# A change to a kernel

A Trainium2 kernel in raw Bass. Each change is traced through the code before it is run; then its result is given, and at the end why.

## The inputs

From the reference program:

~~~python
kernel_name = 'mk_gps_d1_gnn_r8_805a0c'
~~~

The reference program's inputs, by name, type and shape:

~~~text
x: float32 [6250, 256]
src: int32 [100000]
dst: int32 [100000]
edge_attr_4: float32 [100000, 4]
edge_attr_8: float32 [100000, 8]
L0_gnn_w1_s: float32 [64, 64]
L0_gnn_w1_v: float32 [64, 64]
L0_gnn_wsc_s: float32 [64, 64]
L0_gnn_wsc_v: float32 [64, 64]
L0_gnn_w2_s: float32 [128, 64]
L0_gnn_w2_v: float32 [128, 64]
L0_gnn_fc_w1: float32 [8, 64]
L0_gnn_fc_w2: float32 [64, 64]
L0_gnn_fc_w3: float32 [64, 256]
L0_gnn_g_s: float32 [64]
L0_gnn_g_v: float32 [64]
L0_mix_Wq: float32 [256, 256]
L0_mix_Wk: float32 [256, 256]
L0_mix_Wv: float32 [256, 256]
L0_mix_Wm: float32 [256, 256]
L0_mix_W1: float32 [512, 512]
L0_mix_W2: float32 [512, 256]
L0_mix_g1: float32 [256]
L0_mix_b1: float32 [256]
L0_mix_g2: float32 [256]
L0_mix_b2: float32 [256]
L0_ffn_gate_w: float32 [256, 8]
L0_ffn_gate_b: float32 [8]
L0_ffn_w1: float32 [8, 256, 1024]
L0_ffn_b1: float32 [8, 1024]
L0_ffn_w2: float32 [8, 1024, 256]
L0_ffn_b2: float32 [8, 256]
~~~

## The kernel

This version passes the check below. Parts that the changes do not touch are left out, as marked.

~~~python
from contextlib import ExitStack
import concourse.bass as bass
from concourse import mybir
F32 = mybir.dt.float32
I32 = mybir.dt.int32
U32 = mybir.dt.uint32
BF16 = mybir.dt.bfloat16
ALU = mybir.AluOpType
ACT = mybir.ActivationFunctionType
AX = mybir.AxisListType.X
P = 128
MUL = 64
# ... lines 13 to 15 left out
LEAD = 4
G = 16
# ... lines 18 to 20 left out
class Signal:
    def __init__(self, sem, unit=1, lead=0):
        self.sem, self.unit, self.lead = sem, unit, lead
    def credit(self, eng):
        eng.sem_inc(self.sem, self.lead * self.unit)
    def of(self, n):
        return (n + (self.lead + 1)) * self.unit
def wait(eng, signal, n):
    eng.wait_ge(signal.sem, signal.of(n))
class Kernel:
    pass
def program(nc, t, out):
    N, D = t["x"].shape
# ... lines 34 to 40 left out
    CH = 4
    TILES = 16 * -(-((E + NT * P) // P + 2) // 16)
    assert NT == NB and NT % 2 == 1 and 0 < ELAST < GP
    with ExitStack() as ctx:
# ... lines 45 to 47 left out
        k.N, k.D, k.E, k.NT, k.LAST, k.NB, k.ELAST = N, D, E, NT, LAST, NB, ELAST
# ... lines 49 to 62 left out
        k.rec = dram(k, "rec", [(TILES + NT + 3) // CH * CH * P, k.RW], F32)
# ... lines 64 to 102 left out
def edge_weights(k, c):
    D, DUOS = k.D, G // 2
    def sb(name, shape):
        return c.enter_context(k.nc.sbuf_tensor(name, shape, F32))
    k.fc1, k.fc2, k.fc3r = sb("fc1", [P, DUOS, P]), sb("fc2", [P, P]), sb("fc3r", [P, D])
    k.wm, k.w1, k.w2 = sb("wm", [P, 2, D]), sb("w1", [P, 4, 2 * D]), sb("w2", [P, 4, D])
    k.g1, k.b1, k.g2, k.b2 = sb("g1", [P, 2]), sb("b1", [P, 2]), sb("g2", [P, D]), sb("b2", [P, D])
def load_edge_weights(k, eng, done):
    t, D, DUOS = k.t, k.D, G // 2
    loads = []
    for q in range(DUOS):
# ... lines 114 to 128 left out
    for to, of in ((k.g1, "L0_mix_g1"), (k.b1, "L0_mix_b1")):
        for ch in range(2):
            loads.append((to[:, ch:ch + 1], t[of][ch * P:(ch + 1) * P].rearrange("(p a) -> p a", a=1)))
    for to, of in ((k.g2, "L0_mix_g2"), (k.b2, "L0_mix_b2")):
        loads.append((to[:, :], t[of].partition_broadcast(P)))
    for to, of in loads:
        eng.dma_start(to, of).then_inc(done, 16)
    return len(loads)
def expert_weights(k, c):
    M = k.FF // P
    def sb(name, shape):
        return c.enter_context(k.nc.sbuf_tensor("x_" + name, shape, F32))
# ... lines 141 to 152 left out
    for to, of in loads:
# ... lines 154 to 174 left out
def stage_nodes(k):
    nc, t, NT, D, N, LAST = k.nc, k.t, k.NT, k.D, k.N, k.LAST
    ELAST, GP, RW, TILES, CH = k.ELAST, k.GP, k.RW, k.TILES, k.CH
# ... lines 178 to 180 left out
    with ExitStack() as c:
        def sb(name, shape, dt=F32):
            return c.enter_context(nc.sbuf_tensor("n_" + name, shape, dt))
        def bank(name):
            return c.enter_context(nc.psum_tensor("n_" + name, [P, 512], F32))
        def sem(name):
            return new_sem(k, c, "n_" + name)
# ... lines 188 to 207 left out
        before = sb("before", [P, P])
# ... lines 209 to 222 left out
        ind_ready, picked, ranked = Signal(sem("ind_ready")), Signal(sem("picked"), lead=LEAD), Signal(sem("ranked"))
        memsets, x_zeroed, rooted, statd, meant = (sem(s) for s in (
            "memsets", "x_zeroed", "rooted", "statd", "meant"))
        xp_ready = Signal(sem("xp_ready"), lead=LEAD)
        xT_done = Signal(sem("xT_done"), lead=LEAD)
        xt_ready = Signal(sem("xt_ready"), lead=LEAD)
        prod_k = Signal(sem("prod_k"), lead=LEAD)
        prod_v = Signal(sem("prod_v"), lead=LEAD)
        prod_q = Signal(sem("prod_q"), lead=LEAD)
        prod_y = Signal(sem("prod_y"), lead=LEAD)
        k_low, k_exp, k_feat = (Signal(sem(s), lead=LEAD) for s in ("k_low", "k_exp", "k_feat"))
        q_low, q_exp, q_feat = (Signal(sem(s), lead=LEAD) for s in ("q_low", "q_exp", "q_feat"))
        v_copied = Signal(sem("v_copied"), lead=LEAD)
        y_copied = Signal(sem("y_copied"), lead=LEAD)
        kv_added = Signal(sem("kv_added"), lead=LEAD)
        xt_stored = [Signal(sem(f"xt_stored{j}"), 16, lead=1) for j in range(2)]
        stored = [Signal(sem(f"stored{j}"), 48, lead=1) for j in range(2)]
# ... lines 240 to 255 left out
        with nc.Block() as block:
            @block.sync
            def _(sp):
# ... lines 259 to 283 left out
                for x in stored + xt_stored:
                    x.credit(sp)
                spots = k.rec.rearrange("(n q) w -> n (q w)", q=CH)
# ... lines 287 to 336 left out
            def _(dve):
                for s in (xt_ready, k_low, k_feat, q_low, q_feat, picked):
                    s.credit(dve)
# ... lines 340 to 414 left out
                def places():
# ... lines 416 to 446 left out
                    last = k.BANKS - 1
                    for to, h, mask in ((petab[:, :, 0:4], 0, last), (petab[:, :, 4:8], 1, last), (acttab[:, :, 0:4], 2, last), (acttab[:, :, 4:8], 3, 63)):
# ... lines 449 to 470 left out
            def _(act):
                for s in (xp_ready, k_exp, q_exp, v_copied, y_copied):
                    s.credit(act)
# ... lines 474 to 491 left out
                def norm(n, j):
                    act.wait_ge(xT_done.sem, xT_done.of(n - 2))
                    a = acc[:, bass.ds(n, 1), :].rearrange("p a d -> p (a d)")
                    scale, bias = rstd[:, bass.ds(n, 1)], shift[:, bass.ds(n, 1)]
                    nc.scalar.activation(xp[:, j, 0:MUL], a[:, 0:MUL], ACT.Identity, scale=scale, bias=bias)
                    nc.scalar.activation(xp[:, j, MUL:D].rearrange("p (d u) -> p d u", d=3),
                                         a[:, MUL:D].rearrange("p (u d) -> p d u", d=3),
                                         ACT.Identity, scale=scale, bias=bias).then_inc(xp_ready.sem, 1)
                def tile(n, j, turn, ahead):
# ... lines 501 to 510 left out
                    nc.scalar.copy(vf[:, j, :, 0:P], pV[:, 0:D].rearrange("p (c v) -> p c v", c=2)).then_inc(v_copied.sem, 1)
                    wait(act, prod_y, n)
                    act.wait_ge(stored[j].sem, stored[j].of(turn - 1))
                    nc.scalar.activation(ysc[:, j, :, :].rearrange("p m (c v) -> p c m v", c=2),
                                         pY[:, :].rearrange("p (c m v) -> p c m v", c=2, m=2), ACT.Copy, scale=MUL ** -0.5).then_inc(y_copied.sem, 1)
# ... lines 516 to 518 left out
            @block.tensor
            def _(pe):
                for s in (xT_done, prod_k, prod_v, prod_q, prod_y, kv_added):
                    s.credit(pe)
                pe.wait_ge(memsets, 3)
                pe.wait_ge(w_in, 16 * 12)
                pe.wait_ge(w1_in, 16 * 8)
                nc.tensor.matmul(pKV[:, 0:2 * (P + 1)], zer[:, 0:P], zer[:, 0:2 * (P + 1)], start=True, stop=True)
                pe.wait_ge(count_ready, 1)
                nc.tensor.matmul(pR[:, 0:NT], k.ones[:, :], count[:, :], start=True, stop=True)
                nc.tensor.matmul(pR[:, 64:64 + NT], before[:, :], count[:, :], start=True, stop=True).then_inc(totalled, 1)
                def transpose(n, j):
                    wait(pe, xp_ready, n)
                    pe.wait_ge(xt_ready.sem, xt_ready.of(n - 2))
                    for ch in range(2):
                        m = nc.tensor.transpose(pT[j][:, ch * P:(ch + 1) * P], xp[:, j, ch * P:(ch + 1) * P], ident[:, :])
                    m.then_inc(xT_done.sem, 1)
                def add_kv(n, j, rows):
                    wait(pe, k_feat, n)
                    wait(pe, v_copied, n)
                    for ch in range(2):
                        m = nc.tensor.matmul(pKV[:, ch * (P + 1):(ch + 1) * (P + 1)], kf[0:rows, j, ch * P:(ch + 1) * P],
                                             vf[0:rows, j, ch, :], start=False, stop=True, skip_group_check=True)
                    m.then_inc(kv_added.sem, 1)
                def tile(n, j, turn, ahead):
                    if ahead >= 1:
                        transpose(n + 1, 1 - j)
                    wait(pe, xt_ready, n)
                    pe.wait_ge(k_feat.sem, k_feat.of(n - 1))
                    for ch in range(2):
                        m = nc.tensor.matmul(pK[:, 0:D], xt[:, j, ch, :], wk[:, ch, :], start=ch == 0, stop=ch == 1)
                    m.then_inc(prod_k.sem, 1)
                    pe.wait_ge(q_feat.sem, q_feat.of(n - 1))
                    for m_ in range(2):
                        for ch in range(2):
                            m = nc.tensor.matmul(pQ[:, m_ * P:(m_ + 1) * P], wq[:, ch, m_ * P:(m_ + 1) * P], xt[:, j, ch, :],
                                                 start=ch == 0, stop=ch == 1)
                    m.then_inc(prod_q.sem, 1)
                    if not (isinstance(n, int) and n == 0):
                        add_kv(n - 1, 1 - j, P)
                    for ch in range(2):
                        m = nc.tensor.matmul(pV[:, 0:D], xt[:, j, ch, :], wv[:, ch, :], start=ch == 0, stop=ch == 1)
                    m.then_inc(prod_v.sem, 1)
                    pe.wait_ge(y_copied.sem, y_copied.of(n - 1))
                    for ch in range(2):
                        m = nc.tensor.matmul(pY[:, ch * D:(ch + 1) * D], xt[:, j, ch, :],
                                             wg[:, ch, :, :].rearrange("p m v -> p (m v)"), start=True, stop=True)
                    m.then_inc(prod_y.sem, 1)
                transpose(0, 0)
                tiles(pe, tile)
                add_kv(NT - 1, 0, LAST)
        clear_semaphores(k)
def stage_records(k):
    nc, NB, N, D, GP, RW = k.nc, k.NB, k.N, k.D, k.GP, k.RW
    DUOS = G // 2
    AHEAD = 2
    BINS = k.NT
    with ExitStack() as c:
        def sb(name, shape, dt=F32):
            return c.enter_context(nc.sbuf_tensor("e_" + name, shape, dt))
        def bank(name):
            return c.enter_context(nc.psum_tensor("e_" + name, [P, 512], F32))
        def sem(name):
            return new_sem(k, c, "e_" + name)
        attr = sb("attr", [P, 2, P])
        place, shb, keyb = sb("place", [P, 2, G], I32), sb("shb", [P, 2, G, 4]), sb("keyb", [P, 2, G, 2])
        dstb = sb("dstb", [P, 2, G], I32)
        fc1, fc2, fc3, fc3r = k.fc1, k.fc2, sb("fc3", [P, D]), k.fc3r
        attrT, h1, h2 = sb("attrT", [P, P]), sb("h1", [P, DUOS * P]), sb("h2", [P, 2, DUOS * P])
        rec = sb("rec", [P, 2, G, RW])
        node, bin_ = sb("node", [P, 2, G, P], BF16), sb("bin", [P, 2, G, BINS], BF16)
        iota_b, zero_b = sb("iota_b", [P, P], BF16), sb("zero_b", [P, P], BF16)
        pH, pD = bank("pH"), bank("pD")
        pW = [c.enter_context(nc.psum_tensor(f"e_pW{i}", [P, 2, 512], F32)) for i in range(2)]
        mix = Mix(k, c, pH)
        FIRST = 4
        consts, fc_ready, paced = sem("consts"), sem("fc_ready"), sem("paced")
        attr_ready = Signal(sem("attr_ready"))
        attr_turned, attrT_ready, up = Signal(sem("attr_turned")), Signal(sem("attrT_ready")), Signal(sem("up"))
        up_silu = Signal(sem("up_silu"), lead=LEAD)
# ... lines 599 to 604 stand in the diff
        ZW = 8 * -(-k.NEXP * k.CAP * k.W // (P * NB * 8))
        zeros, zeros_in = sb("zeros", [P, ZW]), sem("zeros_in")
        def over_blocks(eng, body):
            for b in range(FIRST):
                body(b, b % 2, b // 2, False, dict(pair=b // 2 - 1, turn=b >= 1, mlp=b >= 2, done=False))
            with eng.Fori(0, (NB - 3 - FIRST) // 2) as i:
                for j in range(2):
                    body(i * 2 + (j + FIRST), j, i + FIRST // 2, False, dict(pair=i + (FIRST // 2 - 1)))
            for b in range(NB - 3, NB):
                body(b, b % 2, b // 2, b == NB - 1, dict(pair=b // 2 - 1))
        def mix_tail(eng, step):
            for b in range(NB, NB + 4):
                seq = dict(seq=min(b, NB + 1)) if step != mix.pe else {}
                for d in range(DUOS):
                    step(eng, b, b % 2, d, b // 2 - 1, attend=False, turn=b == NB, mlp=b < NB + 3, done=b % 2 == 0, **seq)
        def duo_ahead(b, j, d):
            return (b, j, d + AHEAD) if d + AHEAD < DUOS else (b + 1, 1 - j, d + AHEAD - DUOS)
        def duo_of(b, d):
            return b * DUOS + d
        with nc.Block() as block:
            @block.sync
            def _(sp):
                sp.wait_ge(consts, 1)
                rows = k.NEXP * k.CAP
                flat = k.buf[0:rows].rearrange("r d -> (r d)").rearrange("(p w) -> p w", p=P)
                mix.load_q(sp, 0)
                mix.load_q(sp, 1)
                with sp.Fori(0, NB // 2 - 1) as i:
                    for j in range(2):
                        mix.load_q(sp, i * 2 + (j + 2))
                        if j == 0:
                            mix.load_x(sp, i, i * 2, True)
                        sp.dma_start(flat[:, bass.ds(i * (2 * ZW) + j * ZW, ZW)], zeros[:, :]).then_inc(zeros_in, 16)
                mix.load_q(sp, NB - 1)
                mix.load_x(sp, NB // 2 - 1, NB - 3, True)
                mix.load_x(sp, NB // 2, NB - 1, False)
                for b in range(NB - 3, NB - 1):
                    sp.dma_start(flat[:, b * ZW:(b + 1) * ZW], zeros[:, :]).then_inc(zeros_in, 16)
                sp.dma_start(flat[:, (NB - 1) * ZW:], zeros[:, 0:flat.shape[1] - (NB - 1) * ZW]).then_inc(zeros_in, 16)
                sp.wait_ge(zeros_in, 16 * NB)
            @block.gpsimd
            def _(pool):
                nc.gpsimd.memset(zeros[:, :], 0.0).then_inc(consts, 1)
                nc.gpsimd.memset(rec[:, :, :, D + 5:RW], 0.0).then_inc(consts, 1)
                nc.gpsimd.memset(zero_b[:, :], 0.0).then_inc(consts, 1)
                def body(b, j, own, last, mixing):
                    for d in range(DUOS):
# ... lines 652 to 657 stand in the diff
                                                    rec[:, j, g, :], None).then_inc(sent[j].sem, 16)
                over_blocks(pool, body)
                pool.wait_ge(sent[0].sem, sent[0].of(NB // 2))
                pool.wait_ge(sent[1].sem, sent[1].of(NB // 2 - 1))
            @block.scalar
            def _(act):
                for s in (rec_ready, up_silu):
                    s.credit(act)
                mix.credit_act(act)
                def silu(to, of, scale, n):
                    wait(act, up, n)
                    nc.scalar.activation(to, of, ACT.Silu, scale=scale).then_inc(up_silu.sem, 1)
                def prep(b, j, step):
                    if step == 0:
                        wait(act, attr_turned, b)
                        nc.scalar.copy(attrT[:, :], pH[:, 0:P]).then_inc(attrT_ready.sem, 1)
                    elif step in (1, 2):
                        h = step - 1
                        silu(h1[:, h * 512:(h + 1) * 512], pH[:, :], 8 ** -0.5, b * 4 + h)
                    elif step in (3, 4):
                        h = step - 3
                        silu(h2[:, j, h * 512:(h + 1) * 512], pH[:, :], 0.125, b * 4 + 2 + h)
                def scaled(b, j, d):
                    n = duo_of(b, d)
# ... lines 682 to 690 stand in the diff
                            scaled(*duo_ahead(b, j, d))
                        mix.act(act, b, j, d, **mixing)
                        if not last and 1 <= d < 6:
                            prep(b + 1, 1 - j, d - 1)
                act.wait_ge(fc_ready, 1)
                for s in range(5):
                    prep(0, 0, s)
                for d in range(AHEAD):
                    scaled(0, 0, d)
                over_blocks(act, body)
                mix_tail(act, mix.act)
# ... lines 702 to 707 stand in the diff
                dve.wait_ge(fc_ready, 1)
                dve.wait_ge(consts, 3)
                def mark(b, j, own):
                    if not (isinstance(b, int) and b < 2):
                        dve.wait_ge(sent[j].sem, sent[j].of(own - 1))
                    nc.vector.tensor_copy(place[:, j, :], k.rows[:, bass.ds(b * G, G)])
                    nc.vector.tensor_copy(shb[:, j].rearrange("p g f -> p (g f)"), k.sh[:, bass.ds(b * (4 * G), 4 * G)])
                    nc.vector.tensor_copy(dstb[:, j, :], k.dst[:, bass.ds(b * G, G)])
                    nc.vector.tensor_copy(keyb[:, j].rearrange("p g f -> p (g f)"), k.keys[:, bass.ds(b * (2 * G), 2 * G)]).then_inc(fetched.sem, 1)
                    wait(dve, fetched, b)
                    nc.vector.tensor_scalar_mul(rec[:, j, :, D], keyb[:, j, :, 0], -1.0)
                    nc.vector.tensor_copy(rec[:, j, :, D + 1].bitcast(I32), dstb[:, j, :])
                    nc.vector.tensor_copy(rec[:, j, :, D + 2:D + 5], shb[:, j, :, 1:4]).then_inc(marked.sem, 1)
                def codes(b, j, h):
                    if not (isinstance(b, int) and b < 2):
                        wait(dve, counted, duo_of(b - 2, 4 * h + 3))
                    g = slice(h * G // 2, (h + 1) * G // 2)
                    for to, wide, f in ((node, P, 0), (bin_, BINS, 1)):
# ... lines 726 to 731 stand in the diff
                fetch_attr(1, 1)
# ... lines 733 to 740 stand in the diff
                            codes(b + 1, 1 - j, d // 2 - 2)
                        if d == 5 and not (isinstance(b, int) and b + 2 >= NB):
                            wait(dve, attr_turned, b)
                            fetch_attr(b + 2, j)
                        mix.dve(dve, b, j, d, **mixing)
                over_blocks(dve, body)
                mix_tail(dve, mix.dve)
                dve.wait_ge(binned, 1)
                nc.vector.tensor_copy(k.deg[:, :], pD[:, 0:BINS])
            @block.tensor
            def _(pe):
                for s in (w_done, counted):
                    s.credit(pe)
                mix.credit_pe(pe)
                pe.wait_ge(fc_ready, 1)
                pe.wait_ge(consts, 3)
                nc.tensor.matmul(pD[:, 0:BINS], zero_b[:, :], zero_b[:, 0:BINS], start=True, stop=True)
                def prep(b, j, step):
                    if step == 0:
                        wait(pe, attr_ready, b)
                        pe.wait_ge(up_silu.sem, up_silu.of(b * 4 - 1))
                        pe.wait_ge(mix.turned_ready.sem, mix.turned_ready.of(b - 2))
                        nc.tensor.transpose(pH[:, 0:P], attr[:, j, :], k.ident[:, :]).then_inc(attr_turned.sem, 1)
                    elif step in (1, 2):
                        h = step - 1
                        if h == 0:
                            wait(pe, attrT_ready, b)
                        pe.wait_ge(up_silu.sem, up_silu.of(b * 4 + h - 1))
                        for q in range(4):
                            m = nc.tensor.matmul(pH[:, q * P:(q + 1) * P], fc1[:, 4 * h + q, :], attrT[:, :], start=True, stop=True)
                        m.then_inc(up.sem, 1)
                    elif step in (3, 4):
                        h = step - 3
                        wait(pe, up_silu, b * 4 + h + 1)
                        nc.tensor.matmul(pH[:, :], fc2[:, :], h1[:, h * 512:(h + 1) * 512], start=True, stop=True).then_inc(up.sem, 1)
                def weights(b, j, d):
                    n = duo_of(b, d)
# ... lines 778 to 783 stand in the diff
                    m.then_inc(w_done.sem, 1)
                def degrees(b, j, d):
                    if d % 4 == 0:
                        wait(pe, coded, b * 2 + d // 4)
                    for g in (2 * d, 2 * d + 1):
                        m = nc.tensor.matmul(pD[:, 0:BINS], node[:, j, g, :], bin_[:, j, g, :], start=False, stop=True, skip_group_check=True)
                    m.then_inc(counted.sem, 1)
                def body(b, j, own, last, mixing):
                    for d in range(DUOS):
                        if not last or d + AHEAD < DUOS:
                            weights(*duo_ahead(b, j, d))
                        if not last and 1 <= d < 6:
                            prep(b + 1, 1 - j, d - 1)
                        degrees(b, j, d)
                        mix.pe(pe, b, j, d, pre=(up_silu, (b if last else b + 1) * 4 + 3), **mixing)
                for s in range(5):
                    prep(0, 0, s)
                for d in range(AHEAD):
                    weights(0, 0, d)
                over_blocks(pe, body)
                wait(pe, counted, NB * DUOS - 1)
                pe.sem_inc(binned, 1)
                mix_tail(pe, mix.pe)
        clear_semaphores(k)
def stage_sums(k):
    nc, D, RW, TILES = k.nc, k.D, k.RW, k.TILES
    CH = k.CH
    ROUND = 16
    ROUNDS = TILES // ROUND
    CHUNKS, DUOS = ROUND // CH, ROUND // 2
    BANKS = k.BANKS
    MOST = (BANKS - 1) * CNT
    with ExitStack() as c:
        def sb(name, shape, dt=F32):
            return c.enter_context(nc.sbuf_tensor("s_" + name, shape, dt))
        def sem(name):
            return new_sem(k, c, "s_" + name)
        w, y = sb("w", [P, CHUNKS, CH, RW]), sb("y", [P, YSLOTS, D])
        eq = sb("eq", [P, 4, 2, P])
        ev = sb("ev", [P, 2, 2, 3, MUL])
        msg = sb("msg", [P, 4, 2, 9, MUL])
        zero_b = sb("zero_b", [P, P], BF16)
        zeros = zero_b[:, 0:1].to_broadcast([P, CNT])
        tabs = sb("tabs", [64, TILES * 2], I32)
        pO = c.enter_context(nc.psum_tensor("s_pO", [P, BANKS * CNT], F32))
        paced, zeroed, tabs_in, cleared = sem("paced"), sem("zeroed"), sem("tabs_in"), sem("cleared")
        s = lambda name, unit=1: Signal(sem(name), unit, lead=2 * LEAD)
        w_in = [Signal(sem(f"w_in{i}"), 16) for i in range(CHUNKS)]
        y_in = [Signal(sem(f"y_in{i}"), 16) for i in range(YSLOTS)]
        apart, eq_ready = s("apart"), s("eq_ready")
        ev_ready, te_ready, ev2_ready, ev3_ready = s("ev_ready"), s("te_ready"), s("ev2_ready"), s("ev3_ready")
        msg_ready = s("msg_ready")
        summed, kept = s("summed"), s("kept")
        def values(engine, row, col, most):
            return nc.values_load_multi_w_load_instructions(
                tabs[row:row + 1, bass.ds(col, CH)], engines=[engine], min_val=0, max_val=most,
                skip_runtime_bounds_check_because="the table is made on the chip")[1]
        def rounds(eng, body):
            with eng.Fori(0, ROUNDS - 1) as i:
                body(i, False)
            body(ROUNDS - 1, True)
        with nc.Block() as block:
            @block.sync
            def _(sp):
                sp.dma_start(tabs[0:1, :], k.petab.rearrange("(a b) -> a b", a=1)).then_inc(tabs_in, 16)
                sp.dma_start(tabs[32:33, :], k.acttab.rearrange("(a b) -> a b", a=1)).then_inc(tabs_in, 16)
                chunked = k.rec.rearrange("(n q) w -> n (q w)", q=CH)
                def load(i, c_):
                    n = i * CHUNKS + c_
                    sp.dma_start(w[:, c_].rearrange("p q w -> p (q w)"), chunked[bass.ds(n * P, P), :]).then_inc(w_in[c_].sem, 16)
                for c_ in range(CHUNKS):
                    load(0, c_)
                with sp.Fori(0, ROUNDS - 1) as i:
                    for c_ in range(CHUNKS):
                        wait(sp, msg_ready, i * DUOS + (2 * c_ + 1))
                        wait(sp, apart, i * DUOS + (2 * c_ + 1))
                        load(i + 1, c_)
            @block.gpsimd
            def _(pool):
                nc.gpsimd.memset(zero_b[:, :], 0.0).then_inc(zeroed, 1)
# ... lines 864 to 867 left out
                def body(i, last):
# ... lines 869 to 878 left out
            def _(act):
                for x in (apart, eq_ready, kept):
                    x.credit(act)
                act.wait_ge(tabs_in, 32)
                def distance(i, m):
                    n, c_, q0 = i * DUOS + m, m // 2, 2 * (m % 2)
# ... lines 885 to 889 left out
                def indicate(i, m):
                    wait(act, apart, i * DUOS + m)
                    nc.scalar.activation(eq[:, m % 4], eq[:, m % 4], ACT.Relu, scale=-1.0, bias=k.ones[:, 0:1]).then_inc(eq_ready.sem, 1)
                def later(step, i, m, last):
                    if m < DUOS:
                        step(i, m)
                    elif not last:
                        step(i + 1, m - DUOS)
                def keep(t, at, to):
                    act.wait_ge(summed.sem, summed.of(t - 1))
                    act.wait_ge(kept.sem, kept.of(t - 1))
                    nc.scalar.copy(k.sums[:, bass.ds(to, CNT)], pO[:, bass.ds(at, CNT)]).then_inc(kept.sem, 1)
                def body(i, last):
                    for c_ in range(CHUNKS):
                        at = values(mybir.EngineType.Activation, 32, i * (2 * ROUND) + 2 * CH * c_, MOST)
                        to = values(mybir.EngineType.Activation, 32, i * (2 * ROUND) + 2 * CH * c_ + CH, (k.NT - 1) * CNT)
                        for q in range(CH):
                            keep(i * ROUND + (c_ * CH + q), at[q], to[q])
                            if q % 2 == 0:
                                later(distance, i, 2 * c_ + q // 2 + 3, last)
                                later(indicate, i, 2 * c_ + q // 2 + 2, last)
# ... lines 911 to 917 left out
            def _(dve):
                for x in (ev_ready, te_ready, ev2_ready, ev3_ready, msg_ready):
                    x.credit(dve)
                def messages(i, m):
                    n, par = i * DUOS + m, m % 2
# ... lines 923 to 946 left out
                def body(i, last):
# ... lines 948 to 952 left out
            def _(pe):
                summed.credit(pe)
# ... lines 955 to 959 left out
                def body(i, last):
                    for c_ in range(CHUNKS):
                        at = values(mybir.EngineType.PE, 0, i * (2 * ROUND) + 2 * CH * c_, MOST)
                        clear = values(mybir.EngineType.PE, 0, i * (2 * ROUND) + 2 * CH * c_ + CH, MOST)
                        for q in range(CH):
# ... lines 965 to 968 left out
                            if q % 2 == 0:
                                wait(pe, eq_ready, i * DUOS + m)
                                wait(pe, msg_ready, i * DUOS + m)
# ... lines 972 to 976 left out
class Mix:
    def __init__(self, k, c, turn_bank):
        self.k, nc, D = k, k.nc, k.D
        def sb(name, shape, dt=F32):
            return c.enter_context(nc.sbuf_tensor("m_" + name, shape, dt))
        def sem(name):
            return new_sem(k, c, "m_" + name)
# ... lines 984 to 994 left out
        self.q_in, self.x_in = Signal(sem("q_in"), 16), Signal(sem("x_in"), 32)
        s = lambda name, lead=LEAD: Signal(sem(name), lead=lead)
# ... lines 997 to 1012 left out
    def credit_pe(self, pe):
        for s in (self.attended, self.projected, self.turned, self.hidden, self.mlp_out):
            s.credit(pe)
    def pe(self, pe, n, odd, d, pair, attend=True, turn=True, mlp=True, done=True, pre=None):
        nc, k, D = self.k.nc, self.k, self.k.D
# ... lines 1018 to 1062 left out
    def credit_dve(self, dve):
        for s in (self.den_eps, self.den_inv, self.msg_T, self.stat, self.aggr, self.var_eps, self.rstd, self.shift,
                  self.gained, self.acc_msg, self.acc_done):
            s.credit(dve)
    def dve(self, dve, n, odd, d, pair, attend=True, turn=True, mlp=True, done=True, seq=None):
        nc, k, D = self.k.nc, self.k, self.k.D
# ... lines 1069 to 1113 left out
    def credit_act(self, act):
        for s in (self.sqrt, self.normed, self.turned_ready, self.hid_ready, self.mlp_kept, self.out_normed):
            s.credit(act)
    def act(self, act, n, odd, d, pair, attend=True, turn=True, mlp=True, done=True, seq=None):
        nc, D = self.k.nc, self.k.D
# ... lines 1119 to 1121 left out
        if turn and d == 0:
            wait(act, self.turned, n - 1)
            for ch in range(2):
                m = nc.scalar.activation(self.mT[:, ch, 0 if odd else 1, :], self.pT[:, ch * P:(ch + 1) * P], ACT.Identity,
                                         scale=self.g1[:, ch:ch + 1], bias=self.b1[:, ch:ch + 1])
# ... lines 1127 to 1134 left out
        elif d == 3 and out:
            wait(act, self.mlp_out, pair)
            nc.scalar.copy(self.mlp[:, :, :].rearrange("p a b -> p (a b)"), self.pP[:, :]).then_inc(self.mlp_kept.sem, 1)
        if d == 6 and (attend or out):
            wait(act, self.shift, seq)
            if attend:
                nc.scalar.activation(self.mn[:, :], self.pM[:, 0:D], ACT.Identity, scale=self.rs[:, 0:1], bias=self.nb[:, 0:1])\
                    .then_inc(self.normed.sem, 1)
            if out:
                act.wait_ge(self.acc_done.sem, self.acc_done.of(pair * 2 - 1))
                for h in range(2):
                    m = nc.scalar.activation(self.o1[:, h, :], self.mlp[:, h, :], ACT.Identity, scale=self.rs[:, 1 + h:2 + h], bias=self.nb[:, 1 + h:2 + h])
                m.then_inc(self.out_normed.sem, 1)
def stage_gnn(k):
    nc, t, NT, D, N = k.nc, k.t, k.NT, k.D, k.N
# ... lines 1150 to 1152 left out
    with ExitStack() as c:
        def sb(name, shape, dt=F32):
            return c.enter_context(nc.sbuf_tensor("g_" + name, shape, dt))
        def bank(name):
            return c.enter_context(nc.psum_tensor("g_" + name, [P, 512], F32))
        def sem(name):
            return new_sem(k, c, "g_" + name)
# ... lines 1160 to 1171 left out
        s = lambda name: Signal(sem(name), lead=T + 1)
        turned, turned_ready, through, with_sc = (s(x) for x in ("turned", "turned_ready", "through", "with_sc"))
        s = lambda name: Signal(sem(name), lead=LEAD)
# ... lines 1175 to 1181 left out
        with nc.Block() as block:
# ... lines 1183 to 1193 left out
            def _(pool):
                added.credit(pool)
# ... lines 1196 to 1206 left out
            def _(dve):
                for x in (with_sc, squares, eps_in, inv_ready, gained):
                    x.credit(dve)
# ... lines 1210 to 1236 left out
                def body(q, j, turn, behind, ahead):
                    dve.wait_ge(sc_in[j], (turn + 1) * 16)
                    for u in range(T + 2):
# ... lines 1240 to 1243 left out
                        if 0 < u <= T:
                            v = u - 1
                            wait(dve, with_sc, q * T + v)
                            for h, (a, b) in enumerate(((0, MUL), (MUL, D))):
                                m = nc.vector.tensor_tensor_reduce(out=junk[:, v, a:b], in0=o[:, j, v, a:b], in1=o[:, j, v, a:b], scale=1.0 / (b - a),
# ... lines 1249 to 1282 left out
            def _(act):
                for x in (turned_ready, rms_ready):
                    x.credit(act)
# ... lines 1286 to 1288 left out
                def body(q, j, turn):
                    for u in range(T):
# ... lines 1291 to 1293 left out
                        nc.scalar.copy(nT[:, p].rearrange("p a b -> p (a b)"), pT[p][:, :]).then_inc(turned_ready.sem, 1)
# ... lines 1295 to 1306 left out
            def _(pe):
                for x in (turned, through):
                    x.credit(pe)
# ... lines 1310 to 1332 left out
def stage_route(k):
    nc, t, NT, D, N = k.nc, k.t, k.NT, k.D, k.N
# ... lines 1335 to 1339 left out
    with ExitStack() as c:
        def sb(name, shape, dt=F32):
            return c.enter_context(nc.sbuf_tensor("r_" + name, shape, dt))
        def bank(name):
            return c.enter_context(nc.psum_tensor("r_" + name, [P, 512], F32))
        def sem(name):
            return new_sem(k, c, "r_" + name)
# ... lines 1347 to 1362 left out
        before = sb("before", [P, P])
# ... lines 1364 to 1368 left out
        s = lambda name: Signal(sem(name), lead=2 * T)
        ts_ready, turned, turned_ready, gated = (s(x) for x in ("ts_ready", "turned", "turned_ready", "gated"))
        s = lambda name: Signal(sem(name), lead=LEAD)
# ... lines 1372 to 1378 left out
        with nc.Block() as block:
# ... lines 1380 to 1414 left out
            def _(dve):
# ... lines 1416 to 1420 left out
                for x in (tn_kept, logit, centred, chosen, rows_ready):
                    x.credit(dve)
# ... lines 1423 to 1448 left out
                def body(q, j, last):
# ... lines 1450 to 1495 left out
            def _(act):
                for x in (ts_ready, turned_ready, expd):
                    x.credit(act)
# ... lines 1499 to 1501 left out
                def norm(q, j, u):
# ... lines 1503 to 1505 left out
                    nc.scalar.activation(ts[:, j, u, :], k.acc[:, bass.ds(n, 1), :].rearrange("p a d -> p (a d)"), ACT.Identity,
                                         scale=rstd[:, bass.ds(n, 1)], bias=shift[:, bass.ds(n, 1)]).then_inc(ts_ready.sem, 1)
# ... lines 1508 to 1510 left out
                def body(q, j, last):
                    for u in range(T):
# ... lines 1513 to 1515 left out
                        elif not last:
# ... lines 1517 to 1519 left out
                        nc.scalar.copy(tT[:, p].rearrange("p a b -> p (a b)"), pT[p][:, 0:D]).then_inc(turned_ready.sem, 1)
# ... lines 1521 to 1532 left out
            def _(pe):
                for x in (turned, gated, counted):
                    x.credit(pe)
# ... lines 1536 to 1556 left out
                def body(q, j, last):
                    for u in range(T):
                        if u + 1 < T:
                            turn(q, j, u + 1)
                        elif not last:
# ... lines 1562 to 1576 left out
def stage_experts(k):
    nc, D, FF, CAP, N, W = k.nc, k.D, k.FF, k.CAP, k.N, k.W
# ... lines 1579 to 1585 left out
    with ExitStack() as c:
        def sb(name, shape, dt=F32):
            return c.enter_context(nc.sbuf_tensor("x_" + name, shape, dt))
        def bank(name):
            return c.enter_context(nc.psum_tensor("x_" + name, [P, 512], F32))
        def sem(name):
            return new_sem(k, c, "x_" + name)
# ... lines 1593 to 1600 left out
        s = lambda name, unit=1: Signal(sem(name), unit, lead=LEAD)
# ... lines 1602 to 1605 left out
        scaled, flagged, signed, valued, finite, summed = (s(x) for x in (
            "scaled", "flagged", "signed", "valued", "finite", "summed"))
# ... lines 1608 to 1619 left out
        with nc.Block() as block:
# ... lines 1621 to 1635 left out
            def _(pool):
# ... lines 1637 to 1639 left out
                stored.credit(pool)
# ... lines 1641 to 1664 left out
            def _(act):
                for x in (hid_ready, scaled, valued):
                    x.credit(act)
# ... lines 1668 to 1672 left out
                def give_value(n, q):
                    wait(act, signed, n)
                    act.wait_ge(finite.sem, finite.of(n - 2))
                    nc.scalar.activation(value[:, q % 2, :], sign[:, q % 2, :], ACT.Copy, scale=-1e4).then_inc(valued.sem, 1)
                def weigh(e, j, turn):
                    for q in range(QT):
                        wait(act, row_tile, e * R + 2 * q + 1)
                        for r in (2 * q, 2 * q + 1):
                            m = nc.scalar.activation(yo[:, j, r, :], yo[:, j, r, :], ACT.Copy, scale=xb[:, j, r, D:D + 1])
                        m.then_inc(scaled.sem, 1)
# ... lines 1683 to 1687 left out
            def _(dve):
                for x in (turned_ready, row_tile, ids_ready, flagged, signed, finite, summed):
                    x.credit(dve)
# ... lines 1691 to 1696 left out
                def flag(n, j, q):
                    v, h = pair(yo, j, q), q % 2
                    wait(dve, scaled, n)
# ... lines 1700 to 1737 left out
            def _(pe):
                for x in (turned, hidden, out):
                    x.credit(pe)
# ... lines 1741 to 1796 left out
~~~

## The check

Each version is built for the chip and then run in the instruction-level simulator with its race detector on. The run must end, and the outputs must be finite and agree with the reference within bounds. A version can fail by a data race, a semaphore race, a deadlock, NaN or inf, wrong values, a read of memory that it has not written, or a refusal by the build. The simulator fills memory that was never written with NaN and refuses most reads of bytes that still belong to an earlier tile.

## Change 1, to the kernel above

~~~diff
--- before.py
+++ after.py
@@ -599,6 +599,7 @@
         fetched, marked = Signal(sem("fetched")), Signal(sem("marked"))
         w_done = Signal(sem("w_done"), lead=LEAD)
         rec_ready = Signal(sem("rec_ready"), lead=LEAD)
+        odd_ready = Signal(sem("odd_ready"), lead=LEAD)
         sent = [Signal(sem(f"sent{j}"), 16 * G) for j in range(2)]
         coded, counted = Signal(sem("coded")), Signal(sem("counted"), lead=LEAD)
         binned = sem("binned")
@@ -652,6 +653,7 @@
                         if d == 0:
                             wait(pool, marked, b)
                         wait(pool, rec_ready, duo_of(b, d))
+                        wait(pool, odd_ready, duo_of(b, d))
                         pool.sem_inc(paced, 1)
                         for g in (2 * d, 2 * d + 1):
                             pool.indirect_dma_start(k.rec, bass.IndirectOffsetOnAxis(ap=place[:, j, g:g + 1], axis=0),
@@ -682,9 +684,8 @@
                     if d == 0:
                         wait(act, marked, b)
                     wait(act, w_done, n)
-                    for u in range(2):
-                        nc.scalar.activation(rec[:, j, 2 * d + u, 0:P], pW[d % 2][:, u, 0:P], ACT.Copy, scale=shb[:, j, 2 * d + u, 0:1])
-                    nc.scalar.copy(rec[:, j, 2 * d:2 * d + 2, P:D], pW[d % 2][:, :, P:D]).then_inc(rec_ready.sem, 1)
+                    nc.scalar.activation(rec[:, j, 2 * d, 0:P], pW[d % 2][:, 0, 0:P], ACT.Copy, scale=shb[:, j, 2 * d, 0:1])
+                    nc.scalar.copy(rec[:, j, 2 * d, P:D], pW[d % 2][:, 0, P:D]).then_inc(rec_ready.sem, 1)
                 def body(b, j, own, last, mixing):
                     for d in range(DUOS):
                         if not last or d + AHEAD < DUOS:
@@ -702,6 +703,7 @@
             @block.vector
             def _(dve):
                 mix.credit_dve(dve)
+                odd_ready.credit(dve)
                 for to, of, by in ((0, 0, 0.125), (1, 2, 0.125), (2, 1, 0.125), (3, 3, 0.125 * 3 ** -0.5)):
                     m = nc.vector.tensor_scalar(fc3[:, to * MUL:(to + 1) * MUL], fc3r[:, of * MUL:(of + 1) * MUL], by, None, ALU.mult)
                 nc.vector.tensor_copy(iota_b[:, :], k.iota[:, :]).then_inc(fc_ready, 1)
@@ -726,6 +728,10 @@
                         m = nc.vector.tensor_tensor(to[:, j, g, :], iota_b[:, 0:wide].unsqueeze(1).to_broadcast([P, G // 2, wide]),
                                                     keyb[:, j, g, f:f + 1].to_broadcast([P, G // 2, wide]), ALU.is_equal)
                     m.then_inc(coded.sem, 1)
+                def scaled(b, j, d):
+                    wait(dve, w_done, duo_of(b, d))
+                    nc.vector.tensor_scalar(rec[:, j, 2 * d + 1, 0:P], pW[d % 2][:, 1, 0:P], shb[:, j, 2 * d + 1, 0:1], None, ALU.mult)
+                    nc.vector.tensor_copy(rec[:, j, 2 * d + 1, P:D], pW[d % 2][:, 1, P:D]).then_inc(odd_ready.sem, 1)
                 def fetch_attr(b, j):
                     nc.vector.tensor_copy(attr[:, j, :], k.attr[:, bass.ds(b * P, P)]).then_inc(attr_ready.sem, 1)
                 fetch_attr(0, 0)
@@ -733,8 +739,13 @@
                 mark(0, 0, 0)
                 for h in range(2):
                     codes(0, 0, h)
+                wait(dve, marked, 0)
+                for d in range(AHEAD):
+                    scaled(0, 0, d)
                 def body(b, j, own, last, mixing):
                     for d in range(DUOS):
+                        if not last or d + AHEAD < DUOS:
+                            scaled(*duo_ahead(b, j, d))
                         if not last and d == 3:
                             mark(b + 1, 1 - j, own + j)
                         if not last and d in (4, 6):
@@ -778,6 +789,7 @@
                     if d == 0 or d == 4:
                         wait(pe, up_silu, b * 4 + 2 + d // 4)
                     pe.wait_ge(rec_ready.sem, rec_ready.of(n - 2))
+                    pe.wait_ge(odd_ready.sem, odd_ready.of(n - 2))
                     for u in range(2):
                         half = slice(u * MUL, (u + 1) * MUL)
                         m = nc.tensor.matmul(pW[d % 2][:, u, 0:D], h2[half, j, d * P:(d + 1) * P], fc3[half, :], start=True, stop=True)
~~~

### Trace

1. The hunks in order.
- A new semaphore `odd_ready`, lead `LEAD` (4), unit 1, in `stage_records`.
- Pool: `wait(pool, odd_ready, duo_of(b, d))` before the two indirect DMAs of a duo.
- ACT `scaled`: the loop over u goes. Only `rec[:, j, 2 * d, ...]` is written, from `pW[d % 2][:, 0, ...]`.
- DVE: `odd_ready.credit(dve)`.
- DVE: a new `scaled` writes `rec[:, j, 2 * d + 1, 0:P]` and `P:D` from `pW[d % 2][:, 1, ...]`.
- DVE prologue: `wait(dve, marked, 0)`, `scaled` for duos 0 and 1. DVE body: `scaled(*duo_ahead(b, j, d))` at the head of each d.
- PE `weights`: a second wait, `odd_ready.of(n - 2)`.

2. Semaphore arithmetic. `credit` adds 4; `of(n)` is n + 5. Duo n's `tensor_copy` brings the value to 4 + n + 1 = n + 5, so `of(n)` is met exactly when duo n is done. For PE, n = 0 asks 3, n = 1 asks 4 (credit alone), and n = 2 asks 5, which needs duo 0. All increments come from DVE, and waits are `wait_ge` on a rising count. `w_done` gains a second waiter but keeps PE as sole incrementer. The semaphore is made through the same `sem()` as its neighbours, with one name not used elsewhere in the printed list.

3. Number of increments. Prologue: duos 0 and 1. Block 0: d = 0..5 give duos 2..7, d = 6, 7 give `(1, 1, 0)` and `(1, 1, 1)`, duos 8 and 9. A loop trip at b = 4, j = 0 likewise gives duos 34..39 and then 40, 41 for j = 1. Last block: the guard `not last or d + AHEAD < DUOS` keeps d = 0..5, ending at NB*8 - 1. The PE and ACT use the same guard and `duo_ahead`. Pool waits for each duo once, the last for NB*8 - 1. The counts match.

4. PSUM. `pW[i]` is `[P, 2, 512]` F32: u = 0 and u = 1 each take 2 KiB, one bank each. Do ACT and DVE now read one bank together? The Trainium skill's PSUM page says even two reads by different engines on one bank and quadrant collide. ACT reads only `[:, 0, ...]` and DVE only `[:, 1, ...]`, so the banks differ. `pH` and `pD` are separate one-bank tensors. That closes for reader against reader.

5. PE against the readers. Duo n writes `pW[n % 2]`, last read by duo n - 2. The u = 0 bank is released by `rec_ready.of(n - 2)` and the u = 1 bank by `odd_ready.of(n - 2)`, both before the matmuls. Reading: `w_done` is attached to the u = 1 matmul, the later of the two. The TensorE page says matmuls complete in program order, so both banks are complete. `odd_ready` sits on the second DVE read; does that cover the first? VectorE's queue is strict FIFO and the page says the next op does not start until the pipe empties, so the `tensor_scalar` has taken its input and finished before the copy's increment.

6. The scalar operand. `shb[:, j, 2 * d + 1, 0:1]` is `[P, 1]` fp32, written on DVE by `mark`. The VectorE page warns that a same-engine read after write between two consecutive ops, above all of a pointer scalar, can be stale without a semaphore. Is there one? In `mark`, the `shb` copy precedes the `keyb` copy that carries `fetched`, and `wait(dve, fetched, b)` follows on DVE itself. Prologue: `mark(0, 0, 0)` then additionally `wait(dve, marked, 0)`. Block b + 1: `mark(b + 1, ...)` runs at d == 3, and its first `scaled` at d == 6, after that wait. Closed, also for the body without its own `marked` wait.

7. Slot reuse of `rec` and `shb`. `scaled(b, j)` writes `rec[:, j]` that block b - 2's DMAs read. `mark(b)` waits `sent[j].of(own - 1)` on DVE before. At b = 4, own = 2: `of(1)` = 2 * 256 = 512, that is, 32 DMAs of 16, blocks 0 and 2 of slot 0, all landed. At body b = 3, j = 1, `mark(4, 0, own + j)` = 1 + 1 = 2 agrees. For blocks 0 and 1 no earlier reader exists. `shb[:, j]` being overwritten after ACT's even reads is guarded as well: those DMAs start only after `rec_ready`. DVE's own odd reads precede through `odd_ready`, which Pool now awaits too.

8. Who writes each byte of a record? Even g: ACT, 0:P and P:D. Odd g: DVE, 0:P and P:D. D to D + 5: `mark`. D + 5 to RW: Pool's `memset`. The DMA reads `rec[:, j, g, :]` after `marked`, `rec_ready` and `odd_ready`. Nothing is left unwritten, and in columns 0 to D ACT and DVE never write the same row g.

9. Values. Odd rows: pW times shb for 0:P, plain copy for P:D, as the removed u = 1 activation and the two-row copy gave. The even row is unchanged in meaning. Operands: one PSUM tensor and an SBUF scalar, output fp32 in SBUF; legal on VectorE. The form `tensor_scalar(..., None, ALU.mult)` is already used with an immediate; the page allows a pointer scalar.

10. Deadlock, prologue. DVE issues `fc_ready`, both `fetch_attr`, `mark`, `codes` before waiting `w_done` of duo 0. PE's `weights(0, 0, 0)` needs `up_silu` 2, from ACT preps that need `fc_ready`, `attr_ready` and PE only. Duo 1 needs only credit. No cycle.

11. Deadlock, body. DVE step d now waits for PE's `weights` at the head of PE step d. That needs PE steps up to d - 1, `odd_ready` of DVE step d - 2, `rec_ready` of ACT step d - 2, and at d = 6 `up_silu` of `(b + 1) * 4 + 2`, from ACT's `prep(b + 1, ..., 3)` at step 4; at d = 2, value `b * 4 + 3` from the former block's step 5. `degrees(b, 0)` needs `codes(b, ..., 0)`, done by DVE at step 4 of block b - 1, and `degrees(b, 4)` the h = 1 codes at step 6. `prep` step 0 needs `attr_ready` from two blocks' `fetch_attr` ahead. `mark` at d = 3 needs block b - 1's sends, whose last odd duo DVE made at d = 5 of block b - 1. All point backwards.
The remaining edge is `mix.pe` at step d - 1 waiting on a DVE product of step d or later. Those lines are left out. The printed `mix.act` waits `shift` at d == 6, and ACT's `scaled` at step d already waits on PE's step d, so a stage-by-stage order is consistent; nothing printed gives a backward edge.

12. Weighing. Buffers, banks, counts and operands close. The riskiest new access is the pointer scalar `shb` read on the engine that wrote it, closed by `wait(dve, fetched, b)` in `mark`; the bank sharing closes by the u index. Only the unseen waits of `Mix` leave a remainder, as a possible deadlock. The forecast is a pass.

Verdict before the run: it passes the check (chance of passing: 88 in 100).

### Result

The version passed the check. It also gave the right result on a Trainium2 chip.

## Why change 1 passed

A near version failed with a data race:

~~~text
PsumBankConflict: PSUM bank conflict (core 0): DVE READ(e_pW0) and the earlier Activation READ(e_pW0) both use PSUM bank 2, partitions 0-31, and nothing orders them: the earlier instruction is Activation instruction #371 and engine DVE is only synchronized with Activation instructions through #369.
Prior Instruction I-2360 : ACT Activation wait:S[e_w_done]>=5 out=[dt.float32@e_rec_set:[[8448, 128], [1, 128]]] in=[dt.float32@e_pW0_set:[[1024, 128], [1, 128]], 0, dt.float32@e_shb_set:[[128, 128], [1, 1]], 0] func=ActivationFunctionType.Copy 
[cut]
~~~

From that version to this one (the hunks that bear on the fault; 5 others are left out):

~~~diff
--- before.py
+++ after.py
@@ -685,7 +685,6 @@
                         wait(act, marked, b)
                     wait(act, w_done, n)
-                    for u in range(2):
-                        m = nc.scalar.activation(rec[:, j, 2 * d + u, 0:P], pW[d % 2][:, u, 0:P], ACT.Copy, scale=shb[:, j, 2 * d + u, 0:1])
-                    m.then_inc(rec_ready.sem, 1)
+                    nc.scalar.activation(rec[:, j, 2 * d, 0:P], pW[d % 2][:, 0, 0:P], ACT.Copy, scale=shb[:, j, 2 * d, 0:1])
+                    nc.scalar.copy(rec[:, j, 2 * d, P:D], pW[d % 2][:, 0, P:D]).then_inc(rec_ready.sem, 1)
                 def body(b, j, own, last, mixing):
                     for d in range(DUOS):
@@ -730,8 +729,8 @@
                                                     keyb[:, j, g, f:f + 1].to_broadcast([P, G // 2, wide]), ALU.is_equal)
                     m.then_inc(coded.sem, 1)
-                def plain(b, j, d):
+                def scaled(b, j, d):
                     wait(dve, w_done, duo_of(b, d))
-                    wait(dve, marked, b)
-                    nc.vector.tensor_copy(rec[:, j, 2 * d:2 * d + 2, P:D], pW[d % 2][:, :, P:D]).then_inc(plain_ready.sem, 1)
+                    nc.vector.tensor_scalar(rec[:, j, 2 * d + 1, 0:P], pW[d % 2][:, 1, 0:P], shb[:, j, 2 * d + 1, 0:1], None, ALU.mult)
+                    nc.vector.tensor_copy(rec[:, j, 2 * d + 1, P:D], pW[d % 2][:, 1, P:D]).then_inc(odd_ready.sem, 1)
                 def fetch_attr(b, j):
                     nc.vector.tensor_copy(attr[:, j, :], k.attr[:, bass.ds(b * P, P)]).then_inc(attr_ready.sem, 1)
~~~

The easiest place to break was PSUM: ACT and DVE now both evacuate one duo of `pW[d % 2]`, each after the same `w_done`, and nothing orders the two readers. `pW[i]` is `[P, 2, 512]` F32, so each u fills 2 KiB, one whole bank. ACT reads only `pW[d % 2][:, 0, ...]` and DVE only `pW[d % 2][:, 1, ...]`, so they never share a bank. The Trainium skill's PSUM page gives the rule: two engines on one bank and quadrant collide, reads against reads and disjoint columns included.

The near version split by columns. ACT read `pW[d % 2][:, u, 0:P]` for both u, and DVE read `pW[d % 2][:, :, P:D]`, touching both banks. Its message names the pair: a DVE READ of `e_pW0` against Activation #371 (I-2360), bank 2, partitions 0-31, with DVE synchronized only through #369. I-2360 waits `e_w_done` >= 5, which is `of(0)` with lead 4, so duo 0. It reads from offset 0, 128 columns, which is u = 0.

Reuse by PE is held by both `rec_ready.of(n - 2)` and `odd_ready.of(n - 2)`, one per bank. The scalar `shb` is made safe on DVE by `wait(dve, fetched, b)`.

The trace in hindsight. The forecast was right. Step 4 decided it, and its u-index argument is what the near run confirms. Step 5 is false in "the next op does not start until the pipe empties": the VectorE page adds that a next op which is not held starts earlier. By its model this `tensor_copy` is not held after the `tensor_scalar`: same PSUM and SBUF start quadrants, and the pointer scalar lies in SBUF while the tensor input is in PSUM. The conclusion stands on strict FIFO and an increment that fires on completion. The counts in steps 2, 3 and 7 recount correctly. Step 11 rested on left-out `Mix` lines for a PE wait on a later DVE step; the finished run settles that no deadlock arises. The chip result was also right.

To carry over. When PSUM evacuation is split between ScalarE and VectorE without ordering them, check that the split follows whole banks or quadrants rather than columns within a bank and quadrant, and that the PE waits for both readers before refilling.
